# A change to a kernel

A Trainium2 kernel in Tile. Each change is traced through the code before it is run; then its result is given, and at the end why.

## The inputs

From the reference program:

~~~python
kernel_name = 'mk_hybrid_d1_jaxref_r8_485be2'
~~~

The reference program's inputs, by name, type and shape:

~~~text
L0_attn_a_x: float32 [16, 256, 128]
L0_attn_a_w_qkv: float32 [128, 384]
L0_attn_a_w_out: float32 [128, 128]
L0_attn_a_head_scales: float32 [8]
L0_attn_b_Wq: float32 [128, 128]
L0_attn_b_Wk: float32 [128, 128]
L0_attn_b_Wv: float32 [128, 128]
L0_ffn_Wr: float32 [8, 128]
L0_ffn_br: float32 [8]
L0_ffn_W1: float32 [8, 512, 128]
L0_ffn_b1: float32 [8, 512]
L0_ffn_W2: float32 [8, 128, 512]
L0_ffn_b2: float32 [8, 128]
L0_ffn_gamma: float32 [128]
L0_ffn_beta: float32 [128]
~~~

## The kernel

This version passes the check below. Parts that the changes do not touch are left out, as marked.

~~~python
import math
from contextlib import ExitStack
import concourse.bass as bass
import concourse.tile as tile
from concourse import mybir
from concourse.masks import make_causal_mask, make_identity
from concourse._compat import with_exitstack
F32 = mybir.dt.float32
I32 = mybir.dt.int32
AF = mybir.ActivationFunctionType
ALU = mybir.AluOpType
AX = mybir.AxisListType
ENG = mybir.EngineType
PSUM = bass.MemoryType.PSUM
DRAM = bass.MemoryType.DRAM
P = 128
T = 256
NT = T // P
C = 128
HA, DA = 8, 16
# ... lines 21 to 27 stand in the diff
EPS = 1e-5
NEG = -1e30
LAG = {"a": 7, "b": 11}
def tiles_of(ct):
    return 2 * ct + E - 1
# ... lines 33 to 36 left out
C_LT = C_G + E
C_I = C_LT + E * E
C_N = C_I + NEM
@with_exitstack
def block_kernel(
    ctx: ExitStack,
    tc: tile.TileContext,
    x: bass.AP,
    wqT_a: bass.AP,
    wk_a: bass.AP,
    wv_a: bass.AP,
    wo_a: bass.AP,
    hs: bass.AP,
    wq_b: bass.AP,
    wk_b: bass.AP,
    wv_b: bass.AP,
    wr: bass.AP,
    br: bass.AP,
    we: bass.AP,
    gamma: bass.AP,
    beta: bass.AP,
    cst: bass.AP,
    out: bass.AP,
):
    nc = tc.nc
    NBE = x.shape[0] // T
    assert sum(CHUNKS) == NBE
    const = ctx.enter_context(tc.tile_pool(name="const", bufs=1))
    work = ctx.enter_context(tc.tile_pool(name="work", bufs=2))
# ... lines 66 to 73 stand in the diff
        before, open_ = pool_last
        if group is None or (open_ and open_[0][1] != group):
            before = [j for j, _ in open_] or before
            open_ = []
        for j in before:
            tc.add_manual_dep(i.ins, j.name, NOSYNC, reason="order of the source")
        if group is None:
            pool_last[:] = [[i.ins], []]
        else:
            pool_last[:] = [before, open_ + [(i.ins, group)]]
        return i
    xb = [const.tile([P, NT, C], F32, name=f"x{b}") for b in range(NBE)]
    def load_x(b):
        nc.sync.dma_start(
            out=xb[b], in_=x[b * T:(b + 1) * T, :].rearrange("(t p) c -> p t c", p=P)
        )
    def loaded(name, ap, eng=nc.sync):
        t = const.tile(list(ap.shape), F32, name=name)
# ... lines 92 to 97 left out
    wqk_a = const.tile([P, 2, C], F32, name="wqk_a")
# ... lines 99 to 105 left out
    br_sb = const.tile([P, E], F32, name="br_sb")
# ... lines 107 to 109 left out
    xs = [dpool.tile([tiles_of(NT * n) * P, C], F32, name=f"xs{i}") for i, n in enumerate(CHUNKS)]
    os = [dpool.tile([tiles_of(NT * n) * P, C], F32, name=f"os{i}") for i, n in enumerate(CHUNKS)]
    zero = const.tile([P, C], F32, name="zero")
    nc.vector.memset(zero, 0.0)
    for r in xs:
        nc.sync.dma_start(
            out=r.rearrange("(p j) c -> p j c", p=P),
            in_=zero.unsqueeze(1).to_broadcast([P, r.shape[0] // P, C]),
        )
    for b in range(8, NBE):
        load_x(b)
    gamma_sb = const.tile([P, C], F32, name="gamma_sb")
    nc.sync.dma_start(out=gamma_sb, in_=gamma.partition_broadcast(P))
    beta_sb = const.tile([P, C], F32, name="beta_sb")
    nc.sync.dma_start(out=beta_sb, in_=beta.partition_broadcast(P))
    wq_b_sb = loaded("wq_b_sb", wq_b)
    wqk_b = const.tile([P, 2, C], F32, name="wqk_b")
    nc.sync.dma_start(out=wqk_b[:, 1, :], in_=wk_b)
    wv_b_sb = loaded("wv_b_sb", wv_b)
    ident = const.tile([P, P], F32, name="ident")
    make_identity(nc, ident)
    cmask = const.tile([P, P], F32, name="cmask")
    make_causal_mask(nc, cmask, NEG)
    ones = const.tile([P, P], F32, name="ones")
    nc.gpsimd.memset(ones, 1.0)
    mhalf = const.tile([P, NT], F32, name="mhalf")
    nc.gpsimd.memset(mhalf, -0.5)
    mfold = const.tile([P, C], F32, name="mfold")
    nc.vector.scalar_tensor_tensor(
        out=mfold, in0=cst_sb[:, C_DD:C_DD + C], scalar=hs_sb[:, 0:1],
        in1=cst_sb[:, C_ID:C_ID + C], op0=ALU.mult, op1=ALU.add,
    )
    wq_ps = ps_mm.tile([P, C], F32, tag="mm", name="wq_ps")
    nc.tensor.matmul(wq_ps, lhsT=wqT_a_sb, rhs=mfold, start=True, stop=True)
# ... lines 144 to 169 stand in the diff
                ALU.subtract, ALU.mult,
            )
    def transposed(src, n):
        ps = ps_mm.tile([P, T], F32, tag="mm", name=f"tp_{n}")
        for t in range(NT):
            nc.tensor.transpose(ps[:, t * P:(t + 1) * P], src[:, t, :], ident)
        dst = work.tile([P, T], F32, tag="xT2", name=f"xT2_{n}", bufs=3)
        nc.scalar.copy(dst, ps)
        return dst
    class Unit:
        def __init__(self, kind, b):
            self.kind, self.b, self.n = kind, b, f"{kind}{b}"
            self.causal = kind == "a"
            self.nh, self.d = (HA, DA) if self.causal else (HB, DB)
            self.nq = self.nh // 4
# ... lines 185 to 204 stand in the diff
            wqk = wqk_a if self.causal else wqk_b
            ps = ps_mm.tile([P, 2, T], F32, tag="mm", name=f"pj_{self.n}")
            for w in range(2):
                nc.tensor.matmul(
                    ps[:, w, :], lhsT=wqk[:, w, :], rhs=self.xnT, start=True, stop=True
# ... lines 210 to 223 stand in the diff
                nc.tensor.matmul(
                    ps[:, t, :], lhsT=self.xnT[:, t * P:(t + 1) * P], rhs=wv,
                    start=True, stop=True,
                )
            nc.scalar.copy(
                self.va[:, :, :, 0:self.d],
                ps.rearrange("p t (h d) -> p t h d", d=self.d),
            )
        def scores(self, k):
            quad, pair = divmod(k, 2)
            if k == 0:
# ... lines 235 to 241 stand in the diff
            for t, col, nk in blocks:
                def part(t=t, col=col, nk=nk):
                    for j in range(2):
                        r = 32 * (2 * pair + j)
                        nc.tensor.matmul(
                            ps[:, j, col:col + nk],
                            lhsT=qT[r:r + self.d, t * P:(t + 1) * P],
                            rhs=kT[r:r + self.d, 0:nk],
                            start=True, stop=True,
                        )
                parts.append(part)
            def after():
                heads = slice(2 * k, 2 * k + 2)
                if self.causal:
                    dg = ps.rearrange("p j (a k) -> p j a k", k=P)[:, :, 0:3:2, :]
                    nc.vector.tensor_tensor(
                        dg, dg,
                        cmask.unsqueeze(1).unsqueeze(1).to_broadcast([P, 2, 2, P]), ALU.add,
                    )
                    for t, col, nk in blocks:
                        nc.vector.tensor_reduce(
                            self.m[:, t, heads], ps[:, :, col:col + nk],
                            axis=AX.X, op=ALU.max, negate=True,
                        )
                else:
                    nc.vector.tensor_reduce(
                        self.m[:, :, heads].rearrange("p t j -> p j t"),
                        ps.rearrange("p j (t k) -> p j t k", k=T),
                        axis=AX.X, op=ALU.max, negate=True,
                    )
            return parts, after
        def shift(self):
            ps = ps_mm.tile([self.nh, T], F32, tag="mm", name=f"mt_{self.n}")
            for t in range(NT):
# ... lines 276 to 289 stand in the diff
            parts = []
            for t, col, q0 in blocks:
                def part(t=t, col=col, q0=q0):
                    for j in range(2):
                        r = 32 * (2 * pair + j)
                        nc.tensor.matmul(
                            ps[:, j, col:col + T - q0],
                            lhsT=kT[r:r + d1, t * P:(t + 1) * P],
                            rhs=qT[r:r + d1, q0:T],
                            start=True, stop=True,
                        )
                parts.append(part)
            def after():
                w = 2 * T - P if self.causal else 2 * T
                pT = work.tile([P, 2, 512], F32, tag="pT", name=f"pT_{self.n}_{k}", bufs=6)
                nc.scalar.activation(pT[:, :, 0:w], ps[:, :, 0:w], AF.Exp)
                if self.causal:
                    dg = pT.rearrange("p j (a k) -> p j a k", k=P)[:, :, 0:3:2, :]
                    pooled(nc.gpsimd.affine_select(
# ... lines 309 to 313 left out
        def weighted(self, qp):
            ps = ps_mm.tile([P, 2, T], F32, tag="mm", name=f"av_{self.n}_{qp}")
            for i in range(2):
                quad = 2 * qp + i
                for t in range(NT):
                    q0 = P if self.causal and t == 1 else 0
                    for j in range(4):
                        nc.tensor.matmul(
                            ps[32 * j:32 * j + 32, i, q0:T],
                            lhsT=self.va[:, t, quad * 4 + j, :],
                            rhs=self.pT[2 * quad + j // 2]
                            [:, j % 2, t * T:t * T + T - q0],
                            start=(t == 0), stop=(t == 1),
                        )
            av = work.tile([P, 2, T], F32, tag="avs", name=f"avs_{self.n}_{qp}", bufs=4)
            nc.scalar.copy(av, ps)
            self.avs[qp] = av
        def end_a(self):
            d = DA
            ps = ps_mm.tile([P, 2, 2, P], F32, tag="mm", name=f"ot_{self.n}")
# ... lines 334 to 348 left out
            pt = ps_mm.tile([P, T], F32, tag="mm", name=f"onp_{self.n}")
# ... lines 350 to 354 left out
        def end_a3(self):
            py = ps_mm.tile([P, 2, C], F32, tag="mm", name=f"y_{self.n}")
# ... lines 357 to 361 left out
            nc.vector.tensor_tensor(xb[self.b], py, xb[self.b], ALU.add)
        def end_b(self, t):
            d = DB
            if t == 0:
                self.on = work.tile([P, 2, C], F32, tag="on", name=f"on_{self.n}")
            ps = ps_mm.tile([P, 4, P], F32, tag="mm", name=f"ot_{self.n}_{t}")
            for quad in range(4):
                nc.tensor.transpose(
                    ps[:, quad, :], self.avs[quad // 2][:, quad % 2, t * P:(t + 1) * P], ident
                )
            pv = ps.rearrange("p q (j s) -> p (q j) s", s=32)
            rec = small.tile([P, HB], F32, tag="rec", name=f"rec_{self.n}_{t}")
            nc.vector.reciprocal(rec, pv[:, :, d])
            nc.vector.tensor_tensor(
                self.on[:, t, :].rearrange("p (h d) -> p h d", d=d), pv[:, :, 0:d],
                rec.unsqueeze(2).to_broadcast([P, HB, d]), ALU.mult,
            )
            if t == 1:
                pooled(nc.gpsimd.tensor_tensor(xb[self.b], self.on, xb[self.b], ALU.add))
    class Chunk:
        def __init__(self, layer, c):
            self.layer, self.c, self.n = layer, c, f"{layer}{c}"
            self.b0 = sum(CHUNKS[:c])
            self.nb = CHUNKS[c]
            self.ct = NT * self.nb
            self.ne = tiles_of(self.ct)
            self.nbt = (self.ne + TB - 1) // TB
            self.xs, self.os = xs[c], os[c]
            self.tgt, self.tgtT = {}, {}
# ... lines 391 to 399 stand in the diff
            if self.lg is None:
                self.lg = small.tile(
                    [P, self.ct, E], F32, tag="rl", name=f"rl_{self.n}", bufs=2
                )
            tT = self.tgtT.pop(b)
            ps = ps_mm.tile([P, NT, E], F32, tag="mm", name=f"lg_{self.n}_{b}")
            for t in range(NT):
                nc.tensor.matmul(
                    ps[:, t, :], lhsT=tT[:, t * P:(t + 1) * P], rhs=wr_sb,
                    start=True, stop=True,
                )
            t0 = (b - self.b0) * NT
            nc.vector.tensor_tensor(
# ... lines 413 to 419 stand in the diff
            def best(lg, i):
                m = small.tile([P, CT], F32, tag=f"rm{i}", name=f"rm{i}_{self.n}", bufs=1)
                nc.vector.tensor_reduce(m, lg, axis=AX.X, op=ALU.max)
                eq = small.tile(shape, F32, tag="req", name=f"req{i}_{self.n}", bufs=2)
                nc.vector.tensor_tensor(
                    eq, lg, m.unsqueeze(2).to_broadcast(shape), ALU.is_equal
                )
                nc.vector.tensor_tensor(eq, eq, desc, ALU.mult)
                k = small.tile([P, CT], F32, tag="rk", name=f"rk{i}_{self.n}", bufs=2)
                nc.vector.tensor_reduce(k, eq, axis=AX.X, op=ALU.max)
                one = small.tile(shape, F32, tag=f"one{i}", name=f"one{i}_{self.n}", bufs=2)
                nc.vector.tensor_tensor(
# ... lines 432 to 449 stand in the diff
            nc.vector.tensor_scalar(wa, ex, 1.0, None, ALU.add)
            nc.vector.reciprocal(wa, wa)
            nc.vector.tensor_tensor(self.w[:, 1, :], ex, wa, ALU.mult)
        def count(self):
            n = self.ct * E
            ps = ps_mm.tile([n, P], F32, tag="mm", name=f"dt_{self.n}")
# ... lines 456 to 458 left out
            tot = small.tile([n, P], F32, tag="dtot", name=f"dtot_{self.n}", bufs=1)
            nc.vector.tensor_copy(tot, ps)
            self.tot = tot
        def ranks(self):
            n, tot = self.ct * E, self.tot
            ps = ps_mm.tile([P, n + E], F32, tag="mm", name=f"dr_{self.n}")
# ... lines 465 to 471 left out
            nc.tensor.matmul(
                ps[:, n:n + E], lhsT=tot, rhs=cst_sb[0:n, C_G:C_G + E], start=True, stop=True
            )
            rk = small.tile([P, n + E], F32, tag="drk", name=f"drk_{self.n}", bufs=1)
            nc.vector.tensor_copy(rk, ps)
# ... lines 477 to 483 stand in the diff
            nc.vector.tensor_tensor(
                cmp, rk[:, k8:k8 + E].unsqueeze(2).to_broadcast(shape),
                cst_sb[:, C_I:C_I + CT].unsqueeze(1).to_broadcast(shape), ALU.is_gt,
            )
            nt = small.tile([P, E], F32, tag="dn", name=f"dn_{n}", bufs=1)
            nc.vector.tensor_reduce(nt, cmp, axis=AX.X, op=ALU.add)
            shape = [P, E, E]
            lt = small.tile(shape, F32, tag="dl", name=f"dl_{n}", bufs=1)
            nc.vector.tensor_tensor(
                lt, nt.unsqueeze(1).to_broadcast(shape),
                cst_sb[:, C_LT:C_LT + E * E].rearrange("p (a b) -> p a b", b=E), ALU.mult,
            )
            off = small.tile([P, E], F32, tag="do", name=f"do_{n}", bufs=1)
            nc.vector.tensor_reduce(off, lt, axis=AX.X, op=ALU.add)
            shape = [P, CT, E]
            at = small.tile(shape, F32, tag="dA", name=f"dA_{n}", bufs=1)
            nc.vector.tensor_tensor(
# ... lines 501 to 514 stand in the diff
            )
            shape = [P, ne, E]
            cmp = small.tile(shape, F32, tag="dp", name=f"dp_{n}", bufs=1)
            nc.vector.tensor_tensor(
                cmp, cst_sb[:, C_I:C_I + ne].unsqueeze(2).to_broadcast(shape),
                end.unsqueeze(1).to_broadcast(shape), ALU.is_ge,
            )
            te = small.tile([P, ne], F32, tag="dq", name=f"dq_{n}", bufs=1)
            nc.vector.tensor_reduce(te, cmp, axis=AX.X, op=ALU.add)
            ti = small.tile([P, ne], I32, tag="dti", name=f"dti_{n}", bufs=2)
            nc.vector.tensor_scalar(ti, te, float(E - 1), None, ALU.min)
            self.ti = ti
        def scatter(self, t, k):
            i = nc.gpsimd.indirect_dma_start(
                out=self.xs, out_offset=bass.IndirectOffsetOnAxis(
                    ap=self.idx[:, k, t:t + 1], axis=0),
                in_=self.tgt[t // NT][:, t % NT, :], in_offset=None,
                bounds_check=self.ne * P - 1, oob_is_err=False,
            )
            g = f"sc_{self.n}"
# ... lines 535 to 554 stand in the diff
                in_=self.xs[b * TB * P:(b * TB + k) * P, :].rearrange("(j p) c -> p j c", p=P),
            )
            self.s[f"x{b}"] = x4
        def turn_rows(self, b):
            k = min(TB, self.ne - b * TB)
            x4 = self.s.pop(f"x{b}")
            ps = ps_mm.tile([P, TB * P], F32, tag="mm", name=f"xt_{self.n}_{b}")
            for j in range(k):
                nc.tensor.transpose(ps[:, j * P:(j + 1) * P], x4[:, j, :], ident)
            xT = work.tile([P, TB * P], F32, tag="xT", name=f"xT_{self.n}_{b}")
            nc.vector.tensor_copy(xT[:, 0:k * P], ps[:, 0:k * P])
            self.s[f"xT{b}"] = xT
# ... lines 567 to 573 stand in the diff
                    ps[:, f, :], lhsT=w[:, f * P:(f + 1) * P],
                    rhs=self.s[f"xT{b}"][:, j * P:(j + 1) * P], start=True, stop=True,
                )
            for f in range(NF):
                bias = w[:, W_B1 + f:W_B1 + f + 1]
                if f == NF - 1:
                    nc.vector.tensor_scalar(hT[:, f, :], ps[:, f, :], bias, 0.0, ALU.add, ALU.max)
# ... lines 581 to 583 left out
        def down(self, i):
            b, j = divmod(i, TB)
            w, hT = self.s.pop(f"w{i}"), self.s.pop(f"h{i}")
            ps = ps_mm.tile([P, C], F32, tag="mm", name=f"o_{self.n}_{i}")
            for f in range(NF):
                nc.tensor.matmul(
                    ps, lhsT=hT[:, f, :], rhs=w[:, W_2 + f * C:W_2 + (f + 1) * C],
                    start=(f == 0), stop=(f == NF - 1),
                )
# ... lines 593 to 611 stand in the diff
                b, j = divmod(i, TB)
# ... lines 613 to 717 stand in the diff
        for k in range(u.pairs):
            s_at[slot + k] = (u, k)
# ... lines 720 to 774 stand in the diff
                if ps:
                    ps[t]()
                if pt:
                    pt[t]()
            if fs:
# ... lines 780 to 797 stand in the diff
        dtype=np.float32,
    ) / np.sqrt(3.0, dtype=np.float32)
    c = np.zeros((P, C_N), np.float32)
    for h in range(HA):
# ... lines 802 to 805 left out
    c[:, C_DESC:C_DESC + E] = np.arange(E, 0, -1, dtype=np.float32)
    i = np.arange(P)
    c[:, C_U:C_U + P] = i[:, None] < i
    same = i[:, None] % E == i % E
    c[:, C_L:C_L + P] = same & (i[:, None] // E < i // E)
    c[:, C_G:C_G + E] = i[:, None] % E == i[:E]
    c[:, C_LT:C_LT + E * E] = (P * (i[:E, None] > i[:E])).reshape(-1)
    c[:, C_I:C_I + NEM] = P * np.arange(NEM)
    return c
def kernel(**inputs):
# ... lines 816 to 821 left out
    arrays = {
        "x": x.reshape(-1, C),
        "wqT_a": w_qkv[:, 0:C].T,
        "wk_a": w_qkv[:, C:2 * C],
        "wv_a": w_qkv[:, 2 * C:3 * C],
        "wo_a": a["L0_attn_a_w_out"],
        "hs": np.repeat(a["L0_attn_a_head_scales"], DA).reshape(C, 1),
        "wq_b": a["L0_attn_b_Wq"].T,
        "wk_b": a["L0_attn_b_Wk"].T,
# ... lines 831 to 838 left out
        ], axis=2),
# ... lines 840 to 845 left out
    args = [
        nc.dram_tensor(k, v.shape, mybir.dt.from_np(v.dtype), kind="ExternalInput").ap()
        for k, v in arrays.items()
    ]
    args.append(nc.dram_tensor("out_dram", (x.size // C, C), F32, kind="ExternalOutput").ap())
# ... lines 851 to 854 left out
~~~

## The check

Each version is built for the chip and then run in the instruction-level simulator with its race detector on. The run must end, and the outputs must be finite and agree with the reference within bounds. A version can fail by a data race, a semaphore race, a deadlock, NaN or inf, wrong values, a read of memory that it has not written, or a refusal by the build. The simulator fills memory that was never written with NaN and refuses most reads of bytes that still belong to an earlier tile. Tile gives a tile its slot at its first write; tiles of one tag take their slots in the order in which the code first writes them, while other ready work may be reordered; a deadlock over slots is found when the kernel is built.

## Change 1, to the kernel above

~~~diff
--- before.py
+++ after.py
@@ -21,7 +21,7 @@
 HB, DB = 16, 8
 E, F = 8, 512
 NF = F // P
-CHUNKS = (3, 5, 5, 3)
+CHUNKS = (3, 4, 6, 3)
 CTM = NT * max(CHUNKS)
 TB = 4
 W_2, W_B2, W_B1, W_N = F, 2 * F, 2 * F + C, 2 * F + C + NF
@@ -66,8 +66,8 @@
     small = ctx.enter_context(tc.tile_pool(name="small", bufs=4))
     dpool = ctx.enter_context(tc.tile_pool(name="dram", bufs=1, space=DRAM))
     ps_att = ctx.enter_context(tc.tile_pool(name="ps_att", bufs=2, space=PSUM))
-    ps_h = ctx.enter_context(tc.tile_pool(name="ps_h", bufs=2, space=PSUM))
-    ps_mm = ctx.enter_context(tc.tile_pool(name="ps_mm", bufs=2, space=PSUM))
+    ps_mm = ctx.enter_context(tc.tile_pool(name="ps_mm", bufs=4, space=PSUM))
+    ctx.enter_context(tc.manual_schedule(engines={ENG.PE, ENG.DVE, ENG.Activation, ENG.SP}))
     NOSYNC = mybir.DependencyInfo(mybir.DependencyClass.NoSync, mybir.DependencyReason.DATA)
     pool_last = [[], []]
     def pooled(i, group=None):
@@ -144,26 +144,30 @@
     nc.vector.tensor_copy(wqk_a[:, 0, :], wq_ps)
     nc.vector.tensor_scalar(wqk_b[:, 0, :], wq_b_sb, 1.0 / math.sqrt(DB), None, ALU.mult)
     NQK = 3
-    qk_big = [const.tile([P, 2, HB // 4, T], F32, name=f"qk{i}") for i in range(NQK)]
+    qk_big = [const.tile([P, HB // 4, 2, T], F32, name=f"qk{i}") for i in range(NQK)]
     v_big = [const.tile([P, NT, HB, 32], F32, name=f"v{i}") for i in range(NQK)]
     def cleared(kind, i):
         d = DA if kind == "a" else DB
-        nc.vector.memset(qk_big[i][:, 1, :, :], 1.0)
+        nc.vector.memset(qk_big[i][:, :, 1, :], 1.0)
         pooled(nc.gpsimd.memset(v_big[i], 0.0))
         pooled(nc.gpsimd.memset(v_big[i][:, :, :, d:d + 1], 1.0))
     for i in range(NQK):
         cleared("a", i)
+    qk_mem = [dpool.tile([P, 2 * T], F32, name=f"qkm{i}") for i in range(3)]
     order_b = [(NQK - 1 + b) % NQK for b in range(NBE)]
-    def layernorm(src, dst, n):
-        st = small.tile([P, NT, 6], F32, tag="st", name=f"st_{n}")
-        mv = small.tile([P, NT, 2], F32, tag="mv", name=f"mv_{n}")
+    def statistics(src, n):
+        st = small.tile([P, NT, 6], F32, tag="st", name=f"st_{n}", bufs=6)
+        mv = small.tile([P, NT, 2], F32, tag="mv", name=f"mv_{n}", bufs=6)
         for t in range(NT):
             nc.vector.bn_stats(st[:, t, :], src[:, t, :])
         for t in range(NT):
             nc.vector.bn_aggr(mv[:, t, :], st[:, t, :])
-        r = small.tile([P, NT], F32, tag="lnr", name=f"lnr_{n}")
+        r = small.tile([P, NT], F32, tag="lnr", name=f"lnr_{n}", bufs=6)
         pooled(nc.gpsimd.tensor_scalar(r, mv[:, :, 1], EPS, None, ALU.add))
         pooled(nc.gpsimd.tensor_tensor(r, r, mhalf, ALU.pow))
+        return mv, r
+    def normed(src, dst, stats):
+        mv, r = stats
         for t in range(NT):
             nc.vector.tensor_scalar(
                 dst[:, t, :], src[:, t, :], mv[:, t, 0:1], r[:, t:t + 1],
@@ -185,20 +189,21 @@
             self.pairs = self.nh // 2
             if self.causal:
                 i, half = divmod(b % (2 * NQK), 2)
-                self.qk = qk_big[i][:, :, 2 * half:2 * half + 2, :]
+                self.qk = qk_big[i][:, 2 * half:2 * half + 2, :, :]
                 self.va = v_big[i][:, :, HA * half:HA * half + HA, :]
             else:
                 i = order_b[b]
                 self.qk, self.va = qk_big[i], v_big[i]
                 if b < NQK:
                     self.clear = i
+            self.mem = b % len(qk_mem)
             self.pT = {}
             self.avs = {}
         def norm(self):
-            if not self.causal and self.b < NQK:
-                cleared("b", self.clear)
+            self.st = statistics(xb[self.b], self.n)
+        def norm2(self):
             self.xn = work.tile([P, NT, C], F32, tag="xn", name=f"xn_{self.n}")
-            layernorm(xb[self.b], self.xn, self.n)
+            normed(xb[self.b], self.xn, self.st)
         def turn(self):
             self.xnT = transposed(self.xn, self.n)
         def project(self):
@@ -210,14 +215,24 @@
                 )
             sg = work.tile([P, 2, T], F32, tag="qks", name=f"qks_{self.n}")
             nc.scalar.copy(sg, ps)
-            d = self.d
-            for h in range(self.nh):
-                quad, j = divmod(h, 4)
-                nc.scalar.dma_start(
-                    out=self.qk[32 * j:32 * j + d, :, quad, :],
-                    in_=sg[h * d:(h + 1) * d, :, :],
+            self.sg = sg
+        def spread(self):
+            nc.sync.dma_start(
+                out=qk_mem[self.mem].rearrange("p (w t) -> p w t", w=2), in_=self.sg
+            )
+        def spread2(self):
+            d, nq = self.d, self.nq
+            src = qk_mem[self.mem].rearrange(
+                "(q j i) w -> j i q w", q=nq, j=4
+            )
+            for j in range(4):
+                nc.sync.dma_start(
+                    out=self.qk[32 * j:32 * j + d].rearrange("i q w t -> i q (w t)"),
+                    in_=src[j],
                 )
         def values(self):
+            if not self.causal and self.b < NQK:
+                cleared("b", self.clear)
             ps = ps_mm.tile([P, NT, C], F32, tag="mm", name=f"v_{self.n}")
             wv = wv_a_sb if self.causal else wv_b_sb
             for t in range(NT):
@@ -235,7 +250,7 @@
                 self.m = small.tile(
                     [P, NT, self.nh], F32, tag="m", name=f"m_{self.n}", bufs=3
                 )
-            qT, kT = self.qk[:, 0, quad, :], self.qk[:, 1, quad, :]
+            qT, kT = self.qk[:, quad, 0, :], self.qk[:, quad, 1, :]
             ps = ps_att.tile([P, 2, 512], F32, tag="att", name=f"s_{self.n}_{k}")
             blocks = ((0, 0, P), (1, P, T)) if self.causal else ((0, 0, T), (1, T, T))
             parts = []
@@ -276,14 +291,16 @@
                 nc.tensor.transpose(ps[:, t * P:(t + 1) * P], self.m[:, t, :], ident)
             ms = work.tile([self.nh, T], F32, tag="ms", name=f"ms_{self.n}")
             nc.scalar.copy(ms, ps)
+            self.ms = ms
+        def shift2(self):
             for quad in range(self.nq):
-                nc.scalar.dma_start(
-                    out=self.qk[self.d::32, 0, quad, :],
-                    in_=ms[4 * quad:4 * quad + 4, :],
+                nc.sync.dma_start(
+                    out=self.qk[self.d::32, quad, 0, :],
+                    in_=self.ms[4 * quad:4 * quad + 4, :],
                 )
         def weights(self, k):
             quad, pair = divmod(k, 2)
-            qT, kT = self.qk[:, 0, quad, :], self.qk[:, 1, quad, :]
+            qT, kT = self.qk[:, quad, 0, :], self.qk[:, quad, 1, :]
             d1 = self.d + 1
             ps = ps_att.tile([P, 2, 512], F32, tag="att", name=f"st_{self.n}_{k}")
             blocks = ((0, 0, 0), (1, T, P)) if self.causal else ((0, 0, 0), (1, T, 0))
@@ -391,9 +408,14 @@
             self.s = {}
             self.lg = None
         def norm(self, b):
+            self.s[f"st{b}"] = statistics(xb[b], f"{self.n}_{b}")
+        def norm2(self, b):
             t = work.tile([P, NT, C], F32, tag="tgt", name=f"tgt_{self.n}_{b}", bufs=12)
-            layernorm(xb[b], t, f"{self.n}_{b}")
+            normed(xb[b], t, self.s.pop(f"st{b}"))
             self.tgt[b - self.b0] = t
+            pooled(nc.gpsimd.tensor_tensor(
+                xb[b], xb[b], beta_sb.unsqueeze(1).to_broadcast([P, NT, C]), ALU.add
+            ))
         def turn(self, b):
             self.tgtT[b] = transposed(self.tgt[b - self.b0], f"{self.n}_{b}")
         def logits(self, b):
@@ -413,7 +435,7 @@
                 self.lg[:, t0:t0 + NT, :], ps,
                 br_sb.unsqueeze(1).to_broadcast([P, NT, E]), ALU.add,
             )
-        def route(self):
+        def route(self, which):
             CT = self.ct
             shape = [P, CT, E]
             desc = cst_sb[:, C_DESC:C_DESC + E].unsqueeze(1).to_broadcast(shape)
@@ -432,18 +454,23 @@
                     one, eq, k.unsqueeze(2).to_broadcast(shape), ALU.is_equal
                 )
                 return m, one
-            m1, one1 = best(self.lg, 0)
-            lg2 = small.tile(shape, F32, tag="rl2", name=f"rl2_{self.n}", bufs=1)
-            nc.vector.scalar_tensor_tensor(
-                out=lg2, in0=one1, scalar=NEG, in1=self.lg, op0=ALU.mult, op1=ALU.add
-            )
-            m2, one2 = best(lg2, 1)
-            self.one = (one1, one2)
+            if which == 0:
+                self.m1, self.one1 = best(self.lg, 0)
+                self.lg2 = small.tile(shape, F32, tag="rl2", name=f"rl2_{self.n}", bufs=1)
+                nc.vector.scalar_tensor_tensor(
+                    out=self.lg2, in0=self.one1, scalar=NEG, in1=self.lg,
+                    op0=ALU.mult, op1=ALU.add,
+                )
+                return
+            self.m2, self.one2 = best(self.lg2, 1)
+            self.one = (self.one1, self.one2)
             m = small.tile(shape, F32, tag="dm", name=f"dm_{self.n}", bufs=1)
-            nc.vector.tensor_tensor(m, one1, one2, ALU.add)
+            nc.vector.tensor_tensor(m, self.one1, self.one2, ALU.add)
             self.m = m
+        def gates(self):
+            CT = self.ct
             ex = small.tile([P, CT], F32, tag="rex", name=f"rex_{self.n}", bufs=1)
-            nc.vector.tensor_tensor(ex, m2, m1, ALU.subtract)
+            nc.vector.tensor_tensor(ex, self.m2, self.m1, ALU.subtract)
             nc.scalar.activation(ex, ex, AF.Exp)
             self.w = small.tile([P, 2, CT], F32, tag="rw", name=f"rw_{self.n}", bufs=3)
             wa = self.w[:, 0, :]
@@ -477,7 +504,6 @@
             self.rk = rk
         def slots(self):
             CT, n, rk = self.ct, self.n, self.rk
-            ne = self.ne
             k8 = CT * E
             shape = [P, E, CT]
             cmp = small.tile(shape, F32, tag="dc", name=f"dc_{n}", bufs=1)
@@ -501,14 +527,18 @@
                 at, rk[:, 0:k8].rearrange("p (t e) -> p t e", e=E),
                 off.unsqueeze(1).to_broadcast(shape), ALU.add,
             )
-            idx = small.tile([P, 2, CT], I32, tag="didx", name=f"didx_{n}", bufs=3)
-            for k in range(2):
-                sl = small.tile(shape, F32, tag="dsl", name=f"dsl_{n}{k}", bufs=2)
-                nc.vector.tensor_tensor(sl, at, self.one[k], ALU.mult)
-                sf = small.tile([P, CT], F32, tag="dsf", name=f"dsf_{n}{k}", bufs=2)
-                nc.vector.tensor_reduce(sf, sl, axis=AX.X, op=ALU.add)
-                nc.vector.tensor_copy(idx[:, k, :], sf)
-            self.idx = idx
+            self.idx = small.tile([P, 2, CT], I32, tag="didx", name=f"didx_{n}", bufs=3)
+            self.at, self.nt, self.off = at, nt, off
+            self.places(0)
+        def places(self, k):
+            CT, n = self.ct, self.n
+            sl = small.tile([P, CT, E], F32, tag="dsl", name=f"dsl_{n}{k}", bufs=2)
+            nc.vector.tensor_tensor(sl, self.at, self.one[k], ALU.mult)
+            sf = small.tile([P, CT], F32, tag="dsf", name=f"dsf_{n}{k}", bufs=2)
+            nc.vector.tensor_reduce(sf, sl, axis=AX.X, op=ALU.add)
+            nc.vector.tensor_copy(self.idx[:, k, :], sf)
+        def owners(self):
+            n, ne, nt, off = self.n, self.ne, self.nt, self.off
             end = small.tile([P, E], F32, tag="de", name=f"de_{n}", bufs=1)
             nc.vector.scalar_tensor_tensor(
                 out=end, in0=nt, scalar=float(P), in1=off, op0=ALU.mult, op1=ALU.add
@@ -535,20 +565,28 @@
             tc.declare_no_dep(i.ins, group=g, reason="each row is written once")
             tc.add_to_no_dep_group(g, i.ins)
             pooled(i, g)
-        def load(self, b):
+        def registers(self, b):
             k = min(TB, self.ne - b * TB)
-            regs = nc.values_load_multi_w_load_instructions(
+            self.regs = nc.values_load_multi_w_load_instructions(
                 self.ti[0:1, b * TB:b * TB + k], engines=[ENG.SP],
                 min_val=0, max_val=E - 1,
                 skip_runtime_bounds_check_because="a minimum with E - 1 of a count",
             )[1]
-            for j in range(k):
-                w = work.tile([P, W_N], F32, tag="we", name=f"we_{self.n}_{b * TB + j}", bufs=6)
-                nc.sync.dma_start(
-                    out=w,
-                    in_=we[bass.ds(regs[j], 1), :, :].rearrange("a p w -> (a p) w"),
-                )
-                self.s[f"w{b * TB + j}"] = w
+        def load(self, i):
+            if i >= self.ne:
+                return
+            b, j = divmod(i, TB)
+            if j == 0:
+                self.registers(b)
+            w = work.tile([P, W_N], F32, tag="we", name=f"we_{self.n}_{i}", bufs=6)
+            nc.sync.dma_start(
+                out=w, in_=we[bass.ds(self.regs[j], 1), :, :].rearrange("a p w -> (a p) w")
+            )
+            self.s[f"w{i}"] = w
+        def rows(self, b):
+            if b >= self.nbt:
+                return
+            k = min(TB, self.ne - b * TB)
             x4 = work.tile([P, TB, C], F32, tag="x4", name=f"x4_{self.n}_{b}", bufs=2)
             nc.sync.dma_start(
                 out=x4[:, 0:k, :],
@@ -567,7 +605,7 @@
         def up(self, i):
             b, j = divmod(i, TB)
             w = self.s[f"w{i}"]
-            ps = ps_h.tile([P, NF, P], F32, tag="h", name=f"h_{self.n}_{i}")
+            ps = ps_mm.tile([P, NF, P], F32, tag="mm", name=f"h_{self.n}_{i}")
             hT = work.tile([P, NF, P], F32, tag="hT", name=f"hT_{self.n}_{i}", bufs=3)
             for f in range(NF):
                 nc.tensor.matmul(
@@ -593,19 +631,23 @@
             if j == 0:
                 self.s["o4"] = work.tile([P, TB, C], F32, tag="o4", name=f"o4_{self.n}_{b}")
             nc.vector.tensor_tensor(self.s["o4"][:, j, :], ps, w[:, W_B2:W_B2 + C], ALU.add)
+            self.s[f"o{b}"] = self.s["o4"]
+        def store(self, b):
             k = min(TB, self.ne - b * TB)
-            if j == k - 1:
-                nc.sync.dma_start(
-                    out=self.os[b * TB * P:(b * TB + k) * P, :]
-                    .rearrange("(j p) c -> p j c", p=P),
-                    in_=self.s["o4"][:, 0:k, :],
-                )
+            nc.sync.dma_start(
+                out=self.os[b * TB * P:(b * TB + k) * P, :].rearrange("(j p) c -> p j c", p=P),
+                in_=self.s.pop(f"o{b}")[:, 0:k, :],
+            )
+        AHEAD = 4
+        def begin(self):
+            for i in range(self.AHEAD):
+                self.load(i)
+                if i == 0:
+                    self.rows(0)
+            self.rows(1)
         def steps(self):
             def first():
-                self.load(0)
                 self.turn_rows(0)
-                if self.nbt > 1:
-                    self.load(1)
                 self.up(0)
             yield first
             for i in range(1, self.ne + 1):
@@ -613,105 +655,131 @@
                 def one(i=i, b=b, j=j):
                     if i < self.ne:
                         self.up(i)
-                    if j == 0 and b + 1 < self.nbt and b > 0:
-                        self.load(b + 1)
+                    if j == 1 and b > 0:
+                        self.store(b - 1)
                 def two(i=i, b=b, j=j):
                     self.down(i - 1)
+                    self.load(i + self.AHEAD - 1)
                     if j == 2 and b + 1 < self.nbt:
                         self.turn_rows(b + 1)
+                        self.rows(b + 2)
+                    if i == self.ne:
+                        for q in range(self.nbt):
+                            if f"o{q}" in self.s:
+                                self.store(q)
                 yield one
                 yield two
-        def gather(self, b, k):
+        def gather(self, b, k, t):
             q = b - self.b0
-            r = work.tile([P, NT, C], F32, tag=f"r{k}", name=f"r{k}_{self.n}_{b}")
-            for t in range(NT):
-                pooled(nc.gpsimd.indirect_dma_start(
-                    out=r[:, t, :], out_offset=None, in_=self.os,
-                    in_offset=bass.IndirectOffsetOnAxis(
-                        ap=self.idx[:, k, q * NT + t:q * NT + t + 1], axis=0),
-                    bounds_check=self.ne * P - 1, oob_is_err=False,
-                ))
-            self.s[f"r{k}_{b}"] = r
+            if t == 0:
+                self.s[f"r{k}_{b}"] = work.tile(
+                    [P, NT, C], F32, tag=f"r{k}", name=f"r{k}_{self.n}_{b}"
+                )
+            pooled(nc.gpsimd.indirect_dma_start(
+                out=self.s[f"r{k}_{b}"][:, t, :], out_offset=None, in_=self.os,
+                in_offset=bass.IndirectOffsetOnAxis(
+                    ap=self.idx[:, k, q * NT + t:q * NT + t + 1], axis=0),
+                bounds_check=self.ne * P - 1, oob_is_err=False,
+            ))
         def combine(self, b):
             q = b - self.b0
-            y = work.tile([P, NT, C], F32, tag="y", name=f"y_{self.n}_{b}")
-            for t in range(NT):
-                for k in range(2):
+            y = work.tile([P, NT, C], F32, tag="y", name=f"y_{self.n}_{b}", bufs=3)
+            for k in range(2):
+                for t in range(NT):
                     nc.vector.scalar_tensor_tensor(
                         out=y[:, t, :], in0=self.s[f"r{k}_{b}"][:, t, :],
                         scalar=self.w[:, k, q * NT + t:q * NT + t + 1],
                         in1=(y if k else self.tgt[q])[:, t, :], op0=ALU.mult, op1=ALU.add,
                     )
-            layernorm(y, y, f"{self.n}_{b}y")
-            shape = [P, NT, C]
-            pooled(nc.gpsimd.tensor_tensor(
-                y, y, gamma_sb.unsqueeze(1).to_broadcast(shape), ALU.mult
-            ))
-            pooled(nc.gpsimd.tensor_tensor(
-                y, y, beta_sb.unsqueeze(1).to_broadcast(shape), ALU.add
-            ))
-            pooled(nc.gpsimd.tensor_tensor(xb[b], xb[b], y, ALU.add))
-            if self.layer == "D":
-                nc.sync.dma_start(
-                    out=out[b * T:(b + 1) * T, :].rearrange("(t p) c -> p t c", p=P),
-                    in_=xb[b],
-                )
+            self.s[f"y{b}"] = y, statistics(y, f"{self.n}_{b}y")
+        def combine2(self, b):
+            y, (mv, r) = self.s.pop(f"y{b}")
+            for t in range(NT):
+                nc.vector.scalar_tensor_tensor(
+                    out=y[:, t, :], in0=y[:, t, :], scalar=mv[:, t, 0:1], in1=gamma_sb,
+                    op0=ALU.subtract, op1=ALU.mult,
+                )
+            for t in range(NT):
+                nc.vector.scalar_tensor_tensor(
+                    out=xb[b][:, t, :], in0=y[:, t, :], scalar=r[:, t:t + 1],
+                    in1=xb[b][:, t, :], op0=ALU.mult, op1=ALU.add,
+                )
+        def write(self, b):
+            nc.sync.dma_start(
+                out=out[b * T:(b + 1) * T, :].rearrange("(t p) c -> p t c", p=P), in_=xb[b]
+            )
     due = {}
+    now = [0]
     combined = set()
-    ready = []
-    active = {"steps": None, "chunk": None}
-    now = [0]
-    def at(slot, fn):
-        due.setdefault(max(slot, now[0] + 1), []).append(fn)
+    moves = []
+    queue = []
+    active = [None]
+    def moves_in(t):
+        return 2 if t % 2 and t < 2 * start_of["b", CHUNKS[0]] else 1
+    def at(half, fn):
+        due.setdefault(max(half, now[0] + 1), []).append(fn)
+    class Work:
+        def __init__(self, ch, by):
+            self.ch, self.by, self.ready, self.begun = ch, by, None, None
+            self.steps, self.left = ch.steps(), 2 * ch.ne + 1
+    def gathered(ch):
+        later, moves[:] = moves[:], []
+        for b in range(ch.b0, ch.b0 + ch.nb):
+            for k in range(2):
+                for t in range(NT):
+                    moves.append(lambda b=b, k=k, t=t: ch.gather(b, k, t))
+            def then(b=b):
+                at(now[0] + 4, lambda: ch.combine(b))
+                def last():
+                    ch.combine2(b)
+                    combined.add((ch.layer, b))
+                at(now[0] + 7, last)
+                if ch.layer == "D":
+                    at(now[0] + 9, lambda: ch.write(b))
+            moves.append(("then", then))
+        moves.extend(later)
     def expert_step():
-        if active["steps"] is None:
-            if not ready or ready[0][0] > now[0]:
-                return False
-            active["chunk"] = ready.pop(0)[1]
-            active["steps"] = active["chunk"].steps()
-            active["left"] = 2 * active["chunk"].ne + 1
-        fn = next(active["steps"], None)
-        if fn is None:
-            ch = active["chunk"]
-            active["steps"] = None
-            slot = now[0] + 1
-            for b in range(ch.b0, ch.b0 + ch.nb):
+        if active[0] is None:
+            if not queue or queue[0].begun is None or now[0] < queue[0].begun + 3:
+                return
+            active[0] = queue.pop(0)
+        w = active[0]
+        next(w.steps)()
+        w.left -= 1
+        if w.left == 0:
+            active[0] = None
+            gathered(w.ch)
+    def expert_loads():
+        if queue and queue[0].begun is None and queue[0].ready is not None:
+            if now[0] >= queue[0].ready and (active[0] is None or active[0].left <= 4):
+                queue[0].ch.begin()
+                queue[0].begun = now[0]
+    def finished(b, chunk, work_):
+        s = now[0]
+        at(s + 1, lambda: chunk.norm(b))
+        at(s + 4, lambda: chunk.norm2(b))
+        at(s + 5, lambda: chunk.turn(b))
+        at(s + 7, lambda: chunk.logits(b))
+        if b == chunk.b0 + chunk.nb - 1:
+            at(s + 8, lambda: chunk.route(0))
+            at(s + 9, lambda: chunk.route(1))
+            at(s + 11, chunk.count)
+            at(s + 12, chunk.ranks)
+            at(s + 13, chunk.slots)
+            def scatters():
                 for k in range(2):
-                    at(slot, lambda b=b, k=k: ch.gather(b, k))
-                    slot += 1
-                def last(b=b):
-                    ch.combine(b)
-                    combined.add((ch.layer, b))
-                at(slot + 1, last)
-            return expert_step()
-        fn()
-        active["left"] -= 1
-        return True
-    def finished(kind, b, chunk):
-        s = now[0] + 1
-        at(s, lambda: chunk.norm(b))
-        at(s + 1, lambda: chunk.turn(b))
-        at(s + 2, lambda: chunk.logits(b))
-        if b == chunk.b0 + chunk.nb - 1:
-            at(s + 3, chunk.route)
-            at(s + 4, chunk.count)
-            at(s + 5, chunk.ranks)
-            at(s + 6, chunk.slots)
-            n = 0
-            for t in range(chunk.ct):
-                for k in range(2):
-                    at(s + 7 + n // 2, lambda t=t, k=k: chunk.scatter(t, k))
-                    n += 1
-            at(s + 7 + (n + 1) // 2, lambda: ready.append((now[0] + 1, chunk)))
-    chunk_of = {}
-    for layer in "BD":
-        for c in range(len(CHUNKS)):
-            ch = Chunk(layer, c)
-            for b in range(ch.b0, ch.b0 + ch.nb):
-                chunk_of[layer, b] = ch
-    seq = []
-    slot = 6
-    units = [Unit(k, b) for k in "ab" for b in range(NBE)]
+                    for t in range(chunk.ct):
+                        moves.append(lambda t=t, k=k: chunk.scatter(t, k))
+                def then():
+                    work_.ready = now[0] + 2
+                moves.append(("then", then))
+            at(s + 13, scatters)
+            at(s + 14, lambda: chunk.places(1))
+            at(s + 15, chunk.owners)
+            at(s + 16, chunk.gates)
+    seq = [("a", b) for b in range(NBE)] + [("b", b) for b in range(NBE)]
+    units = [Unit(*u) for u in seq]
+    slot = 10
     s_at, st_at = {}, {}
     for u in units:
         u.start = slot
@@ -720,55 +788,63 @@
             st_at[slot + k + LAG[u.kind]] = (u, k)
         slot += u.pairs
     last_slot = slot + LAG["b"]
+    start_of = {(u.kind, u.b): u.start for u in units}
+    chunk_of = {}
+    for layer in "BD":
+        for c in range(len(CHUNKS)):
+            ch = Chunk(layer, c)
+            by = 2 * (start_of["b", ch.b0] - 16) if layer == "B" else 2 * last_slot
+            w = Work(ch, by)
+            queue.append(w)
+            for b in range(ch.b0, ch.b0 + ch.nb):
+                chunk_of[layer, b] = ch, w
+    spare = [w for w in queue if w.ch.layer == "D" and w.ch.c >= len(CHUNKS) - 2]
     for u in units:
-        S = u.start
-        if u.kind == "b":
-            def norm(u=u):
-                while ("B", u.b) not in combined:
-                    wait_for(u)
-                u.norm()
-        else:
-            norm = u.norm
-        at(S - 5, norm)
-        at(S - 4, u.turn)
-        at(S - 3, u.project)
-        at(S - 2, u.values)
-        at(S + u.pairs, u.shift)
+        S, lag = 2 * u.start, 2 * LAG[u.kind]
+        def norm(u=u):
+            assert u.kind == "a" or ("B", u.b) in combined, (u.n, now[0] // 2)
+            u.norm()
+        at(S - 18, norm)
+        at(S - 15, u.norm2)
+        at(S - 14, u.turn)
+        at(S - 12, u.project)
+        at(S - 10, u.spread)
+        at(S - 9, u.values)
+        at(S - 8, u.spread2)
+        at(S + 2 * u.pairs, u.shift)
+        at(S + 2 * u.pairs + 2, u.shift2)
         for qp in range(u.nq // 2):
-            at(S + LAG[u.kind] + 4 * qp + 5, lambda u=u, qp=qp: u.weighted(qp))
-        e = S + LAG[u.kind] + u.pairs + 2
-        ch = chunk_of["B" if u.kind == "a" else "D", u.b]
+            at(S + lag + 8 * qp + 9, lambda u=u, qp=qp: u.weighted(qp))
+        e = S + lag + 2 * u.pairs + 3
         if u.kind == "a":
             at(e, u.end_a)
             at(e + 1, u.end_a2)
-            def end(u=u, ch=ch):
+            def end(u=u):
                 u.end_a3()
-                finished(u.kind, u.b, ch)
-            at(e + 2, end)
+                finished(u.b, *chunk_of["B", u.b])
+            at(e + 3, end)
         else:
             at(e, lambda u=u: u.end_b(0))
-            def end(u=u, ch=ch):
+            def end(u=u):
                 u.end_b(1)
-                finished(u.kind, u.b, ch)
+                finished(u.b, *chunk_of["D", u.b])
             at(e + 1, end)
-    def wait_for(u):
-        raise RuntimeError(f"{u.n} in slot {now[0]} waits for the experts")
-    PACE, TAIL = 2.25, 4.0
-    start_of = {(u.kind, u.b): u.start for u in units}
     def pace():
-        if now[0] >= last_slot:
-            return TAIL
-        ch = active["chunk"]
-        if active["steps"] is None or ch.layer == "D":
-            return PACE
-        left = start_of["b", ch.b0] - 10 - now[0]
-        return max(PACE, active["left"] / max(left, 1))
-    credit = [0.0]
-    def run():
-        while now[0] < last_slot or due or ready or active["steps"] is not None:
-            i = now[0]
-            s = s_at.get(i)
-            st = st_at.get(i)
+        t = now[0]
+        if t >= 2 * last_slot:
+            return 2.0
+        rate, total = 0.0, 0
+        for w in ([active[0]] if active[0] else []) + queue:
+            if w in spare:
+                continue
+            total += w.left
+            rate = max(rate, total / max(w.by - t, 1))
+        return rate
+    credit = 0.0
+    while now[0] < 2 * last_slot or due or moves or queue or active[0]:
+        i, half = divmod(now[0], 2)
+        if half == 0:
+            s, st = s_at.get(i), st_at.get(i)
             ps, fs = s[0].scores(s[1]) if s else ([], None)
             pt, ft = st[0].weights(st[1]) if st else ([], None)
             for t in range(2):
@@ -780,18 +856,22 @@
                 fs()
             if ft:
                 ft()
-            fns = due.pop(i, [])
-            credit[0] += pace()
-            n = int(credit[0])
-            credit[0] -= n
-            for k in range(max(n, len(fns))):
-                if k < len(fns):
-                    fns[k]()
-                if k < n:
-                    expert_step()
-            now[0] += 1
-    with tc.manual_schedule(engines={ENG.PE}):
-        run()
+        n = moves_in(now[0])
+        while moves and (n > 0 or isinstance(moves[0], tuple)):
+            m = moves.pop(0)
+            if isinstance(m, tuple):
+                m[1]()
+            else:
+                m()
+                n -= 1
+        expert_loads()
+        credit = min(credit + pace(), 3.0)
+        while credit >= 1.0:
+            expert_step()
+            credit -= 1.0
+        for fn in due.pop(now[0], []):
+            fn()
+        now[0] += 1
 def _constants(np):
     dirs = np.array(
         [[(i >> 2 & 1) * 2 - 1, (i >> 1 & 1) * 2 - 1, (i & 1) * 2 - 1] for i in range(HA)],
~~~

### Trace

1. Diff, in order:
- `CHUNKS` becomes (3,4,6,3), changing ct, ne and `CTM`.
- `ps_h` is dropped, `ps_mm` gets 4 slots, and manual order covers PE, DVE, Activation and SP.
- `qk_big` becomes [P,4,2,T]; `qk_mem` is three DRAM tiles.
- `layernorm` splits into `statistics`/`normed` (tags st, mv, lnr, bufs 6).
- `Unit`: `norm2`, `spread`, `spread2`, `shift2`; `cleared("b")` moves to `values`.
- `Chunk`: `norm2` adds beta to xb; `route` is split, with `gates`, `places`, `owners`.
- Experts: `registers`, `load(i)`, `rows`, `store`, `begin`; tag h becomes mm.
- `gather` per t; `combine2`, `write`; the driver runs in half slots.

2. Shapes. ct = 6, 8, 12, 6 gives ne = 2ct+7 = 19, 23, 31, 19 and nbt = 5, 6, 8, 5. In `count`, n = 96 ≤ 128 partitions; `ranks` needs 104 fp32, under one bank. The constants follow `CTM`.

3. PSUM. att is [P,2,512] fp32, two banks times two slots = 4. mm tiles reach 2 KiB (`h`: 4×128×4), times 4 = 4. The total is 8, the PSUM page's count. SBUF growth is small: y gains 1 KiB, and the routing tiles grow by about 1 KiB.

4. Does the DRAM bounce put each head in its place? `sg` row h*d+i goes to `qk_mem`. "(q j i) w" with nq=2 gives i=16, and nq=4 gives i=8. Row (q*4+j)*d+i lands at partition 32j+i, index q, with w=0 for q and w=1 for k. `scores` and `weights` read `[:, quad, 0/1, :]`. The shift row `self.d::32, quad, 0` and the ones in `[:, :, 1, :]` agree. The DMA page says two DMAs need a semaphore between them; `qk_mem` is a Tile-tracked tile, so the read waits for the write.

5. Does `cleared("b")` in `values` come too late or too early? Values runs at S-9, before `spread2` at S-8. Unit b0 uses index 2, last used by a11, whose `weighted` is at 108+23=131; b0 clears at 139. b1: 147 against 155. b2: 163 against 171. b3 reuses index 2: values at 187, and b0's last `weighted` is also at 187, but b0 was appended first. b0's last `weights` is slot 92 = half 184; b3's `spread2` is 188. These hold.

6. With four engines in source order, a tile may deadlock if its slot is freed only later in the source. Weights tag we, bufs 6: `two(i)` runs `down(i-1)` and then loads i+3, so w(i)..w(i+3), 4 live. `begin` with `left <= 4` meets two unfinished weights, plus 4 = 6. x4, bufs 2: `turn_rows(b+1)` precedes `rows(b+2)`; `begin` of the next chunk comes after the last turn (i=14 of 19). o4: store(0) at one(5), block 1 allocated at two(5); the last block is stored at i==ne.

7. tgt has 12 slots and one chunk now holds 6. B allocations fall at 52+8b: b finishes at S+28 = 48+8b, plus 4. Deadlines `by` are 116, 164, 228, 324. Since `pace` is at least left/(by-t), an expert chunk ends by half by-1 if it starts in time.
- Chunk 0: scatters 78 to 85, ready 87, steps from 90, 39 steps in 26 halves.
- Chunk 1: scatters queued at 109, preempted by gathers 116 to 123, end at 128, ready 130, steps from 133, 47 in 31 halves.
- Chunk 2: ready near 186, 63 steps in about 39 halves.
All stay below the credit cap of 3.

8. Tight points. b14 at 164 makes 3..14 = 12 live. b15 allocates at 172; gathers of batch 3 run 164 (1), 165 (2), 166 (1), so `combine(3)` is due at 170, before 172. D allocations fall at 194+16b: D2 at 226 makes B7..15 plus 3 = 12. D3 at 242 follows `combine(7)` at 235. D14 at 418 makes 12; D15 at 434 follows chunk D1, which ends by 425, gathers 426 to 429, combine 433. One half of margin, in order.

9. Does the assertion `("B", u.b) in combined` fire? b0's norm is at 148-18 = 130; combine 122, `combine2` 125. b3: 178 against 173. b7: 242 against 238. b13: 338, with chunk 3 done near 290. It holds.

10. r0/r1 have 2 slots while moves reach 1.5 per half before 196. With chunk 1 starting at 164, the third batch's first gather is traced at 169, before `combine` of the first at 170. That Pool gather waits for DVE. Would DVE need a Pool instruction queued behind it? Between the two stands `chunk.norm` of b15 (169), whose Pool result is read at 172. The fourth batch at 172 awaits combine at 173; `combine2` at 173 uses statistics from 170, ahead on Pool. For chunk 0, 121 against 122: statistics at 121 and 122 are read at 124 and 125. Starting one half earlier only moves the window; the `values` memset at 171 feeds Activation, not that combine. After 196, combine falls at F+8 and the third batch's gather at F+9. No cycle closes.

11. Other tags. didx, 3: at D1's slots (299) chunk 3, D0 and D1 are live. rw, 3: at 446 at most D1, D2, D3. dti, 2: chunk 3's last register read is near 271, before D1's owners at 301. y, 3: combine to `combine2` is 3 halves. st/mv/lnr, 6, live three halves. ms, xn and qks are consumed before the second successor.

12. Values. `places(1)` is traced at s+14; the k=1 scatters follow at least six k=0 scatters, so idx is written first. `owners` at s+15 and `gates` at s+16 precede the experts. `combine2` computes (y-mean)*gamma, times r, plus xb, with beta already added after `normed` read xb; algebraically the same as before. The xb accesses are tracked, and `write` at +9 follows `combine2` at +7.

13. Legality. Pool touches only SBUF; mm tiles are written by PE and evacuated by DVE or Activation. The rearranges merge contiguous w and t.

14. No fault was met. The riskiest access is the tgt slot of D15 at 434, closed by `at(now[0] + 4, lambda: ch.combine(b))` placing the release at 433; the r0 gather ahead of its combine is next. Remaining doubt lies in the tightness of these counts and in left-out lines. The forecast is a pass.

Verdict before the run: it passes the check (chance of passing: 82 in 100).

### Result

The version read memory that it had not written, or went out of bounds.

~~~text
RuntimeError: Attempt to read data for sbuf tensor o4_B1_5_4157 (id: 603) accessed memory that's potentially conflicting with
  - o4_B1_3_3727 (line 632, id: 537)
~~~

## Trying a fix

The message says that a read of `o4_B1_5` met bytes still owned by `o4_B1_3`, the earlier tile in its slot. `down` keeps the current tile under `self.s["o4"]`; the added `self.s[f"o{b}"]` spells the same key when b is 4. In B1, ne = 23 and nbt = 6. `one(21)` runs `store(4)`, which pops "o4"; then `down(20)` puts block 5 back under "o4". At i == 23 the closing loop finds "o4" for q = 4 and runs `store(4)` on block 5's tile with k = 4, though only three columns are written. B0 has no block 5 and escapes; B2, D1 and D2 repeat the slip. The repair must give each block one unambiguous key. Using `f"o{b}"` throughout removes the alias; narrowing the loop would leave it.

~~~diff
--- before.py
+++ after.py
@@ -630,7 +630,6 @@
                 )
             if j == 0:
-                self.s["o4"] = work.tile([P, TB, C], F32, tag="o4", name=f"o4_{self.n}_{b}")
-            nc.vector.tensor_tensor(self.s["o4"][:, j, :], ps, w[:, W_B2:W_B2 + C], ALU.add)
-            self.s[f"o{b}"] = self.s["o4"]
+                self.s[f"o{b}"] = work.tile([P, TB, C], F32, tag="o4", name=f"o4_{self.n}_{b}")
+            nc.vector.tensor_tensor(self.s[f"o{b}"][:, j, :], ps, w[:, W_B2:W_B2 + C], ALU.add)
         def store(self, b):
             k = min(TB, self.ne - b * TB)
~~~

Each block now has its own key, set at j == 0 and popped once by its `store`, after its last `down`. At i == ne only the short last block remains, stored with k = 3 after three writes. Tags, slots and instruction order otherwise stay, so no space is added. The remaining risk is a second fault in later chunks, the final combines or the b units, which the stopped run may not have reached. A pass is likelier than not. Chance of passing: 82 in 100.

The patched version passed the check.

The run confirms the cause and the cure: with one key per block, the closing loop meets only the short last block, and all chunks agree with the reference; the patched version was not run on a chip. One hunk was changed, so it is tested alone. It adds no order and gives up no part of the change; the delayed `store(b - 1)` stays. No other key built in the printed lines collides. The "must" in the attempt is too strict: by the code, a closing loop that stored only block `nbt - 1` would also have dropped the second `store(4)`, while leaving the two names one key (not run).

## Why change 1 failed

The rule is that of the dictionary: equal strings are one key, so a fixed name that equals an expansion of a formatted one shares its entry, which does harm where the two should hold different things or one of them should be absent. The first kernel was protected because it had no `f"o{b}"` key; it stored `self.s["o4"]` directly at `j == k - 1`.

By the code a chip would be harmed too: in B1 the second `store(4)` overwrites block 4's rows of `os` with block 5's results and stale bytes, and `gather` reads whichever of those rows the routing has filled (not run).

The trace in hindsight. Step 6 went wrong: "o4: store(0) at one(5), block 1 allocated at two(5); the last block is stored at i==ne." The slot timing is right, but it assumed that the closing loop finds only the last block. The dictionary keys were never spelled out.

Running B1's last trip with q from 0 to 5 would have shown two hits, q = 4 and q = 5, where one was expected.

Step 12 treated values as settled without asking which rows each `store` writes. Step 14's "No fault was met" and its forecast of a pass fall with it. The trace named no fault at all; the patched version needed no change to its slot counts.

To carry over. When a change adds formatted keys such as `f"o{b}"` to a dictionary that already holds fixed names, expand the keys for every index and look for an equal string. Run the closing flush loop by hand for a chunk that goes past the colliding index.
